# A change to a kernel

A Trainium2 kernel in raw Bass. Each change is traced through the code before it is run; then its result is given, and at the end why.

## The inputs

From the reference program:

~~~python
kernel_name = 'mk_flamingo_gated_d1_seqx_r8_ed53b6'
~~~

The reference program's inputs, by name, type and shape:

~~~text
x: float32 [32, 64, 256]
ctx_2048: float32 [32, 64, 256]
mask_BxS2_bk0: bool [32, 64]
g_xattn: float32 [1]
g_ffn: float32 [1]
L0_ffn_gate_w: float32 [16, 256]
L0_ffn_w1: float32 [16, 352, 256]
L0_ffn_w2: float32 [16, 256, 176]
L0_ffn_shared_w1: float32 [704, 256]
L0_ffn_shared_w2: float32 [256, 352]
~~~

## The kernel

This version passes the check below. Parts that the changes do not touch are left out, as marked.

~~~python
from contextlib import ExitStack
import concourse.bass as bass
from concourse import mybir
B, S, M, D = 32, 64, 64, 256
P = 128
N = B * S
T = N // P
BT = P // S
KC = D // P
G = 4
NGRP = T // G
GT = G * P
E, I, TOPK = 16, 176, 6
IC = 2
IR = I // IC
SI = 352
SC = -(-SI // P)
W1C = KC * 2 * I
ROW = D + E
U = 8
R = 4
ST = (TOPK * N + E * (P - 1)) // P
SW = -(-ST // U) * U
EPS = 1e-5
MASKED = -1e30 * D ** 0.5
# ... lines 26 to 32 stand in the diff
def sparse_block(nc, x, ctx_n, ctx_t, mask, gates, gate_w, w1, w1s, w2, w2s, consts, sel, out):
    f32, f32r, f16 = mybir.dt.float32, mybir.dt.float32r, mybir.dt.float16
    u8, i32, u32 = mybir.dt.uint8, mybir.dt.int32, mybir.dt.uint32
    ALU, ACT, AX = mybir.AluOpType, mybir.ActivationFunctionType, mybir.AxisListType
    rows_dram = nc.dram_tensor("rows_dram", (N + P, ROW), f32, kind="Internal").ap()
    sums = [nc.dram_tensor(f"sum_{k}", (N + P, D), f32, kind="Internal").ap() for k in "xy"]
    with ExitStack() as stack:
        def sem(name):
            return stack.enter_context(nc.semaphore(name))
        def allocator(s):
            return lambda name, shape, dt=f32: s.enter_context(nc.sbuf_tensor(name, shape, dt))
        sb = allocator(stack)
        W1h, W1l = sb("W1h", [P, E, KC, 2 * I], f32r), sb("W1l", [P, E, KC, 2 * I], f32r)
        const = sb("const", [P, C_END])
        gates_in, gate_tanh, half_tanh = sb("gates_in", [P, 2]), sb("gate_tanh", [P, 2]), sb("half_tanh", [P, 1])
        rows = sb("rows", [P, G, ROW])
        xTh, xTl = sb("xTh", [P, KC * GT], f32r), sb("xTl", [P, KC * GT], f32r)
        y = sb("y", [P, G, D])
        chosen = sb("chosen", [P, T, E], f16)
# ... lines 52 to 55 left out
        ones, zeros16 = sb("ones", [P, P], f16), sb("zeros16", [P, (T + 1) * E], f16)
        tiles_of, expert_of = sb("tiles_of", [P, E]), sb("expert_of", [P, 2])
        prefix = sb("prefix", [P, 2, 8 + E])
        wide = sb("wide", [P, 2, T * E])
        base = sb("base", [P, 2, E])
        places = sb("places", [P, T, 8])
        place_bits = sb("place_bits", [P, 3, T * 8], i32)
        tile_no, slot_no = sb("tile_no", [P, T, 8], f16), sb("slot_no", [P, T, 8], f16)
        first = ExitStack()
        sb = allocator(first)
# ... lines 66 to 71 stand in the diff
        Gh, Gl = gate_parts_r[:, :, 0, :], gate_parts_r[:, :, 1, :]
        raw_gate = sb("raw_gate", [P, KC, E])
        mask_words = sb("mask_words", [BT, T, P // 4], i32)
        mask_in = mask_words[:, :, :].bitcast(u8)
        any_valid, selector = sb("any_valid", [BT, T]), sb("selector", [BT, P])
# ... lines 77 to 87 stand in the diff
        act_s = sb("act_s", [P, 2, GT])
        hsh, hsl = sb("hsh", [P, SC, GT], f32r), sb("hsl", [P, SC, GT], f32r)
        zero = sb("zero", [P, ROW])
        first.close()
        HOT_BYTES = 2 * HOT * TOPK * (P + 2 * SW)
        hot = ExitStack()
        sb = allocator(hot)
        hot_slot = sb("hot_slot", [P, HOT, P, TOPK], f16)
        hot_tile01 = sb("hot_tile01", [P, HOT, SW, TOPK], f16)
        hot_tile = sb("hot_tile", [P, HOT, SW, TOPK], f16)
        hot.close()
        later = ExitStack()
        sb = allocator(later)
# ... lines 101 to 108 stand in the diff
        part = sb("part", [P, NGRP, 2, G, D])
        last.close()
        bank = stack.enter_context(nc.psum_tensor("bank", [P, 8, 512], f32))
        xnT_ps = bank[:, 0:2, :].rearrange("p b (t c n) -> p (b t) c n", t=2, c=KC)
        read_ps = bank[:, 0:2, :].rearrange("p b (t n) -> p (b t) n", t=2)
        score_ps = bank[:, 2, :].rearrange("p (t n) -> p t n", t=G)
        x2T_ps = [bank[:, b, :].rearrange("p (t c n) -> p t c n", t=2, c=KC) for b in (7, 3)]
        logit_ps = bank[:, 3, 0:G * 2 * E].rearrange("p (t q e) -> p t q e", t=G, q=2)
        outs_ps = [bank[:, b, :].rearrange("p (t n) -> p t n", t=2) for b in (3, 6)]
        gate_ps, up_ps = [bank[:, 4, :], bank[:, 6, :]], [bank[:, 5, :], bank[:, 7, :]]
        valid_ps = bank[:, 7, 0:T]
        rank_ps = bank[:, 0, 0:(T + 1) * E].rearrange("p (t e) -> p t e", e=E)
        inverse_ps = bank[:, 1, 0:SW]
        expert_ps = bank[0:1, 2, 0:P]
        gT_ps, gu_ps, hT_ps, y_ps = bank[:, 0:2, :], bank[:, 2:4, :], bank[:, 4:6, :], bank[:, 6:8, :]
# ... lines 124 to 136 stand in the diff
        rstd_made = [sem("rstd_made"), sem("rstd2_made")]
        shift_made = sem("shift_made")
        xn_made, xnT_done, xnT_made = sem("xn_made"), sem("xnT_done"), sem("xnT_made")
        scored, max_made, exp_made = sem("scored"), sem("max_made"), sem("exp_made")
        probsT_done, probsT_made, readout_done = sem("probsT_done"), sem("probsT_made"), sem("readout_done")
        x2n_made = sem("x2n_made")
        x2T_done, xTh_made, xTl_made = sem("x2T_done"), sem("xTh_made"), sem("xTl_made")
        logits_done, logits_shifted, route_exp, weights_made = (
            sem("logits_done"), sem("logits_shifted"), sem("route_exp"), sem("weights_made"))
        s_up_done, s_tanh_made, s_act_made, s_high_made, s_low_made, s_last_low_made = (
            sem("s_up_done"), sem("s_tanh_made"), sem("s_act_made"), sem("s_high_made"), sem("s_low_made"),
            sem("s_last_low_made"))
        s_down_done, s_out_made = sem("s_down_done"), sem("s_out_made")
        ranked, places_made = sem("ranked"), sem("places_made")
        hot_made, hot_scaled, hot_used = (
            sem("hot_made"), sem("hot_scaled"), sem("hot_used"))
        ids_made, expert_counted, expert_turned, expert_made = (
            sem("ids_made"), sem("expert_counted"), sem("expert_turned"), sem("expert_made"))
        vector_step, pool_step = sem("vector_step"), sem("pool_step")
        gathered = [sem(f"gathered_{k}") for k in range(R)]
        scattered = [sem(f"scattered_{k}") for k in range(R)]
        c_xT_done, c_xTh_made, c_xTl_made = sem("c_xT_done"), sem("c_xTh_made"), sem("c_xTl_made")
        c_up_done, c_tanh_made, c_gated_made, c_hidden_made = (
            sem("c_up_done"), sem("c_tanh_made"), sem("c_gated_made"), sem("c_hidden_made"))
        c_hT_done, c_hTh_made, c_hTl_made, c_down_done, c_y_made = (
            sem("c_hT_done"), sem("c_hTh_made"), sem("c_hTl_made"), sem("c_down_done"), sem("c_y_made"))
        parts_in = [sem(f"parts_in_{g}") for g in range(NGRP)]
        summed, out_stored = sem("summed"), sem("out_stored")
        block = stack.enter_context(nc.Block())
        identity = const[:, C_IDENT:C_IDENT + P]
        def wait(eng, s, value):
            if not (isinstance(value, int) and value <= 0):
                eng.wait_ge(s, value)
        def groups(eng, body):
            body(0)
            with eng.Fori(1, NGRP - 2) as n:
                body(n)
            body(NGRP - 2, front=False)
# ... lines 175 to 188 left out
        def turn_experts(eng, i, before):
            turns_made[0] += 1
            regs = [eng.alloc_register(f"expert_{turns_made[0]}_{q}") for q in range(before + U)]
            eng.load(regs, tile_expert[0:1, bass.ds(i * U - before, len(regs))])
            return {q - before: bass.RuntimeValue.of_register_unchecked(reg, min_val=0, max_val=E - 1)
                    for q, reg in enumerate(regs)}
        def high2(act, q):
            act.wait_ge(raw2_in[q % RAW2], 16 * (q // RAW2 + 1))
            nc.scalar.copy(W2h[:, 2 * q:2 * q + 2, :, :].rearrange("p e c n -> p (e c n)"),
                           raw2[:, q % RAW2, :, :].rearrange("p e n -> p (e n)")).then_inc(high2_made, 1)
        def low2(eng, engine, q):
            eng.wait_ge(high2_made, q + 1)
            at = slice(2 * q, 2 * q + 2)
            engine.tensor_tensor(W2l[:, at, :, :].rearrange("p e c n -> p (e c n)"),
                                 raw2[:, q % RAW2, :, :].rearrange("p e n -> p (e n)"),
                                 W2h[:, at, :, :].bitcast(f32).rearrange("p e c n -> p (e c n)"),
                                 ALU.subtract).then_inc(low2_made[q in BY_POOL2], 1)
# ... lines 206 to 211 left out
        def _(sp):
            def load_x(g):
                wait(sp, moments_made[0], g)
                wait(sp, x2_stored, (g - 1) * 16)
                wait(sp, x2n_made, g - 1)
                sp.dma_start(x_in[:, g % 2, :, :],
                             x[bass.ds(g * GT, GT), :].rearrange("(t p) d -> p t d", p=P)).then_inc(x_arrived, 16)
            def load_ctx(g):
                wait(sp, moments_made[1], g)
                sp.dma_start(ctxT_in[:, :, :, :], ctx_t[:, bass.ds(g * G, G), :, :]).then_inc(ctx_arrived, 16)
                sp.dma_start(ctx_in[:, :, :], ctx_n[bass.ds(g * GT, GT), :].rearrange("(t p) d -> p t d", p=P)
                             ).then_inc(ctx_arrived, 16)
            def load_piece(k, src, cols, made):
                wait(sp, low_made, made)
                sp.dma_start(raw[:, k, 0:cols], src).then_inc(raw_in[k], 16)
            def store_x2(g):
# ... lines 228 to 241 stand in the diff
                sp.dma_start(dst, src).then_inc(consts_in, 16)
            load_ctx(0)
            load_x(1)
            load_piece(0, w1s[:, 0, :], 2 * SI, 0)
            load_piece(1, w1s[:, 1, :], 2 * SI, 0)
            load_piece(2, w2s[:, :], SC * D, 0)
            for k in range(3):
                load_piece((3 + k) % 4, w1[k, :, :], W1C, k)
            sp.wait_ge(zero_made, 1)
            sp.dma_start(rows_dram[N:N + P, :], zero[:, :]).then_inc(pads_stored, 16)
            for total in sums:
# ... lines 253 to 258 stand in the diff
                    load_x(n + 2)
# ... lines 260 to 283 stand in the diff
                for a in range(2):
                    sp.dma_start(part[:, g, a, :, :],
                                 sums[a][g * GT:(g + 1) * GT, :].rearrange("(t p) d -> p t d", p=P)
                                 ).then_inc(parts_in[g], 16)
            for g in range(NGRP):
                sp.wait_ge(summed, g + 1)
                sp.dma_start(out[g * GT:(g + 1) * GT, :].rearrange("(t p) d -> p t d", p=P),
                             part[:, g, 0, :, :]).then_inc(out_stored, 16)
            sp.wait_ge(out_stored, 16 * NGRP)
        @block.tensor
        def _(pe):
# ... lines 295 to 298 left out
            def transpose_xn(g):
                pe.wait_ge(xn_made, g + 1)
                wait(pe, moments_made[1], g)
                for t in range(G):
                    for c in range(KC):
                        end = nc.tensor.transpose(xnT_ps[:, t, c, :], xn[:, t, c * P:(c + 1) * P], identity)
                end.then_inc(xnT_done, 1)
            def scores(g):
                pe.wait_ge(ctx_arrived, g * 32 + 32)
                pe.wait_ge(xnT_made, g + 1)
                for t in range(G):
                    nc.tensor.matmul(score_ps[:, t, :], selector_r[:, :],
                                     bias[:, bass.ds(g * G + t, 1), :].rearrange("b t m -> b (t m)"),
                                     start=True, stop=False)
                    for c in range(KC):
                        end = nc.tensor.matmul(score_ps[:, t, :], xnT[:, t, c, :], ctxT_in[:, t, c, :],
                                               start=False, stop=c == KC - 1)
                end.then_inc(scored, 1)
            def transpose_probs(g):
                pe.wait_ge(exp_made, g + 1)
                for t in range(G):
                    end = nc.tensor.transpose(score_ps[:, t, :], probs[:, t, :], identity)
                end.then_inc(probsT_done, 1)
            def readout(g):
                pe.wait_ge(probsT_made, g + 1)
                for t in range(G):
                    end = nc.tensor.matmul(read_ps[:, t, :], probsT[:, t, :], ctx_in[:, t, :], start=True, stop=True)
                end.then_inc(readout_done, 1)
            def transpose_x2n(g, h):
                pe.wait_ge(x2n_made, g + 1)
                wait(pe, logits_shifted, g)
                wait(pe, s_act_made, 3 * g - 1)
                for t in range(2):
                    for c in range(KC):
                        end = nc.tensor.transpose(x2T_ps[h][:, t, c, :], rows[:, 2 * h + t, c * P:(c + 1) * P], identity)
                end.then_inc(x2T_done, 1)
            def logits(g):
                pe.wait_ge(xTl_made, 2 * g + 2)
                wait(pe, s_out_made, 2 * g - 1)
# ... lines 338 to 342 left out
            def shared_up(g, c, parts=(0, 1)):
                pe.wait_ge(xTl_made, 2 * g + 2)
                if c == 1:
                    wait(pe, s_out_made, 2 * g)
                wait(pe, s_act_made, 3 * g + c - 1)
# ... lines 348 to 356 left out
            def shared_down(g, h, rows_read):
# ... lines 358 to 369 left out
                end.then_inc(s_down_done, 1)
# ... lines 371 to 381 left out
            def body(n, front=True):
# ... lines 383 to 388 left out
                if front:
# ... lines 390 to 392 left out
                if front:
# ... lines 394 to 402 left out
            n = NGRP - 1
# ... lines 404 to 407 left out
            pe.wait_ge(weights_made, NGRP)
            nc.tensor.matmul(bank[:, 0, 0:(T + 1) * E], ones[:, :], zeros16[:, :], start=True, stop=False)
            nc.tensor.matmul(bank[:, 0, 0:T * E], tri[:, :], chosen[:, :, :].rearrange("p t e -> p (t e)"),
                             start=False, stop=False)
            for t in range(T):
                later_tiles = chosen[:, t:t + 1, :].to_broadcast([P, T - t, E])
                end = nc.tensor.matmul(rank_ps[:, t + 1:T + 1, :], ones[:, :], later_tiles,
                                       start=False, stop=t == T - 1)
            end.then_inc(ranked, 1)
# ... lines 417 to 423 stand in the diff
                end.then_inc(hot_used, 1)
                if t == 1:
                    shared_down(n, 1, 2 * NGRP)
# ... lines 427 to 430 left out
            def step(j, k, i, experts):
                static = isinstance(j, int)
                def transpose_rows(j1, k1, i1):
                    pe.wait_ge(gathered[k1], i1 * 16 + 16)
                    wait(pe, c_xTl_made, j1 - 1)
                    for c in range(KC):
                        end = nc.tensor.transpose(gT_ps[:, k1 % 2, c * P:(c + 1) * P],
                                                  rows[:, k1 % R, c * P:(c + 1) * P], identity)
# ... lines 439 to 443 left out
                if not static or j < ST:
                    e = experts[k]
                    pe.wait_ge(c_xTl_made, j + 1)
                    wait(pe, c_hidden_made, j - 1)
                    for c in range(KC):
                        at = slice((k % 2) * 2 * P + c * P, (k % 2) * 2 * P + (c + 1) * P)
                        end = split_product(gu_ps[:, k % 2, 0:2 * I], xTh[:, at], xTl[:, at],
                                            W1h[:, bass.ds(e, 1), c, :].rearrange("p e n -> p (e n)"),
                                            W1l[:, bass.ds(e, 1), c, :].rearrange("p e n -> p (e n)"),
                                            c == 0, c == KC - 1)
                    end.then_inc(c_up_done, 1)
                if static and j == 1:
                    pe.wait_ge(low2_made[False], E // 2 - len(BY_POOL2))
                    pe.wait_ge(low2_made[True], len(BY_POOL2))
                if (not static) or 1 <= j <= ST:
                    k1 = (k - 1) % R
                    pe.wait_ge(c_hidden_made, j)
                    wait(pe, c_hTl_made, j - 2)
                    for c in range(IC):
                        end = nc.tensor.transpose(hT_ps[0:IR, k1 % 2, c * P:(c + 1) * P],
                                                  hidden[:, k1 % 2, c * IR:(c + 1) * IR], identity)
                    end.then_inc(c_hT_done, 1)
                if (not static) or 2 <= j <= ST + 1:
# ... lines 467 to 469 left out
                    wait(pe, c_y_made, j - 3)
                    for c in range(IC):
                        end = split_product(y_ps[:, k2 % 2, 0:D], hTh[:, k2 % 2, c, :], hTl[:, k2 % 2, c, :],
                                            W2h[:, bass.ds(e, 1), c, :].rearrange("p e n -> p (e n)"),
                                            W2l[:, bass.ds(e, 1), c, :].rearrange("p e n -> p (e n)"),
                                            c == 0, c == IC - 1)
# ... lines 476 to 478 left out
            pe.wait_ge(s_out_made, 2 * NGRP)
            slot_tiles(pe, step, lambda i: turn_experts(pe, i, 0 if isinstance(i, int) and i == 0 else R))
        @block.scalar
        def _(act):
# ... lines 483 to 492 left out
            def exp_scores(g):
                act.wait_ge(max_made, g + 1)
                for t in range(G):
                    end = nc.scalar.activation(probs[:, t, :], score_ps[:, t, :], ACT.Exp, bias=small[:, 1, t:t + 1],
                                               scale=D ** -0.5, accum_out=small[:, 2, t:t + 1])
                end.then_inc(exp_made, 1)
            def copy_probsT(g):
                act.wait_ge(probsT_done, g + 1)
                nc.scalar.copy(probsT[:, :, :].rearrange("p t n -> p (t n)"), bank[:, 2, :]).then_inc(probsT_made, 1)
            def high_x2n(g, h):
                act.wait_ge(x2T_done, 2 * g + h + 1)
                nc.scalar.copy(xTh[:, :].rearrange("p (c t n) -> p t c n", c=KC, t=G)[:, 2 * h:2 * h + 2, :, :],
                               x2T_ps[h]).then_inc(xTh_made, 1)
            def exp_logits(g):
                act.wait_ge(logits_shifted, g + 1)
                nc.scalar.activation(router[:, 0, :, :], router[:, 1, :, :], ACT.Exp).then_inc(route_exp, 1)
            def shared_tanh(g, c):
                act.wait_ge(s_up_done, 3 * g + c + 1)
                if c == 0:
                    wait(act, s_last_low_made, g)
                else:
                    wait(act, s_low_made, 2 * g + c - 1)
# ... lines 515 to 517 left out
            def shared_high(g, c):
                act.wait_ge(s_act_made, 3 * g + c + 1)
                if c == 0:
                    wait(act, s_down_done, 2 * g)
                r = srows(c)
                nc.scalar.copy(hsh[0:r, c, :], act_s[0:r, c % 2, :]).then_inc(s_high_made, 1)
            def shared_out(g, h):
                act.wait_ge(s_down_done, 2 * g + h + 1)
                wait(act, shared_stored[h], g * 16)
# ... lines 527 to 530 left out
            def high_expert(e, k, value):
                high(k, W1h[:, bass.ds(e, 1), :, :].rearrange("p e c n -> p (e c n)"), W1C, value)
# ... lines 533 to 541 left out
            high(2, W2sh[:, :, :].rearrange("p c n -> p (c n)"), SC * D, 16)
            norm_x(1)
            copy_xnT(1)
            high_expert(0, 3, 16)
            def body(n, front=True):
                def expert(k):
                    high_expert(n * 4 + 4 + k, (3 + k) % 4, n * 16 + (32 if k == 0 else 48))
                shared_tanh(n, 0)
                copy_probsT(n + 1)
                shared_high(n, 0)
                exp_logits(n)
                expert(0)
                if front:
                    norm_x(n + 2)
                shared_tanh(n, 1)
                expert(1)
                shared_tanh(n, 2)
                shared_high(n, 1)
                if front:
                    copy_xnT(n + 2)
                high_x2n(n + 1, 0)
                high_x2n(n + 1, 1)
                shared_high(n, 2)
                expert(2)
                if front:
# ... lines 567 to 577 left out
            n = NGRP - 1
            shared_tanh(n, 0)
            shared_high(n, 0)
            exp_logits(n)
# ... lines 582 to 584 left out
            def scale_hot(t):
                act.wait_ge(hot_made, t + 1)
                if t >= HOT:
                    act.wait_ge(hot_used, t - HOT + 1)
# ... lines 589 to 606 stand in the diff
                def high_rows(j1, k1):
                    act.wait_ge(c_xT_done, j1 + 1)
                    nc.scalar.copy(xTh[:, (k1 % 2) * 2 * P:(k1 % 2 + 1) * 2 * P], gT_ps[:, k1 % 2, 0:2 * P]
# ... lines 610 to 618 left out
                if (not static) or 1 <= j <= ST:
                    act.wait_ge(c_hT_done, j)
                    nc.scalar.copy(hTh[:, (k - 1) % 2, :, :], hT_ps[0:IR, (k - 1) % 2, 0:IC * P].rearrange(
                        "p (c n) -> p c n", c=IC)).then_inc(c_hTh_made, 1)
                if (not static) or 2 <= j <= ST + 1:
                    k2 = (k - 2) % R
                    act.wait_ge(c_down_done, j - 1)
                    wait(act, scattered[k2], (i * (U // R) + (k - 2) // R) * 16)
                    nc.scalar.copy(y[:, k2, :], y_ps[:, k2 % 2, 0:D]).then_inc(c_y_made, 1)
            act.wait_ge(shared_stored[0], 16 * NGRP)
            act.wait_ge(shared_stored[1], 16 * NGRP)
            slot_tiles(act, step)
        @block.vector
        def _(dve):
            def chained(ins, value):
                ins.then_inc(vector_step, 1)
                dve.wait_ge(vector_step, value)
            def chain_over():
                dve.sem_clear(vector_step)
            def x_tile(g, t):
                return x_in[:, bass.ds(g % 2, 1), t, :].rearrange("p g d -> p (g d)")
            def moments_of(k, g):
                first = 2 if k else 1
                for t in range(G):
                    end = nc.vector.bn_stats(stats[:, k, t, :],
                                             x_tile(g, t))
                chained(end, first)
                for t in range(G):
                    end = nc.vector.bn_aggr(moments[:, k, t, :], stats[:, k, t, :])
                end.then_inc(moments_made[k], 1)
                chain_over()
            def rstd_here(g, k):
                n = newton[:, k, :, :]
                dve.wait_ge(moments_made[k], g + 1)
                chained(nc.vector.tensor_scalar(n[:, 0, :], moments[:, k, :, 1], EPS, None, ALU.add), 1)
                nc.vector.tensor_scalar(n[:, 1, :], n[:, 0, :], -0.5, None, ALU.mult)
                chained(nc.vector.tensor_scalar(n[:, 2, :].bitcast(i32), n[:, 0, :].bitcast(i32), -0.5,
                                                float(0x5f3759df), ALU.mult, ALU.add), 2)
                for q, (src, dst) in enumerate(((2, 5), (5, 6), (6, 7))):
                    chained(nc.vector.tensor_tensor(n[:, 3, :], n[:, src, :], n[:, src, :], ALU.mult), 3 + 3 * q)
                    chained(nc.vector.tensor_tensor(n[:, 4, :], n[:, 3, :], n[:, 1, :], ALU.mult), 4 + 3 * q)
# ... lines 660 to 665 left out
            def norm(g, k, dst):
                dve.wait_ge(rstd_made[k], g + 1)
                for t in range(G):
                    end = nc.vector.tensor_scalar(dst[:, t, 0:D],
                                                  x_tile(g, t),
                                                  moments[:, k, t, 0:1], newton[:, k, 7, t:t + 1],
                                                  ALU.subtract, ALU.mult)
                return end
            def norm_x(g):
                norm(g, 0, xn).then_inc(xn_made, 1)
            def score_max(g):
                dve.wait_ge(scored, g + 1)
                chained(nc.vector.tensor_reduce(out=small[:, 0, :], in_=score_ps, axis=AX.X, op=ALU.max), 1)
                nc.vector.tensor_scalar(small[:, 1, :], small[:, 0, :], -(D ** -0.5), None, ALU.mult
                                        ).then_inc(max_made, 1)
                chain_over()
            def attend(g):
                dve.wait_ge(exp_made, g + 1)
                chained(nc.vector.reciprocal(small[:, 3, :], small[:, 2, :]), 1)
                chained(nc.vector.tensor_tensor(small[:, 4, :], small[:, 3, :], valid_gate[:, bass.ds(g * G, G)],
                                                ALU.mult), 2)
                chain_over()
                dve.wait_ge(readout_done, g + 1)
                for t in range(G):
                    xt = x_tile(g, t)
                    end = nc.vector.scalar_tensor_tensor(out=xt, in0=read_ps[:, t, :], scalar=small[:, 4, t:t + 1],
                                                         in1=xt, op0=ALU.mult, op1=ALU.add)
                chained(end, 1)
            def norm_x2(g):
                wait(dve, rows_stored, g * 16)
                norm(g, 1, rows).then_inc(x2n_made, 1)
            def low_x2n(g, h):
                dve.wait_ge(xTh_made, 2 * g + h + 1)
                view = [a.rearrange("p (c t n) -> p t c n", c=KC, t=G)[:, 2 * h:2 * h + 2, :, :]
# ... lines 700 to 704 left out
            def route(g):
                dve.wait_ge(logits_done, g + 1)
                chained(nc.vector.tensor_copy(router[:, 0, :, :], logit_ps[:, :, 1, :]), 1)
                chained(nc.vector.tensor_tensor(router[:, 2, :, :], logit_ps[:, :, 0, :], router[:, 0, :, :], ALU.add), 2)
                chained(nc.vector.tensor_reduce(out=rsmall[:, 0, :], in_=router[:, 2, :, :], axis=AX.X, op=ALU.max), 3)
                nc.vector.tensor_tensor(router[:, 1, :, :], router[:, 2, :, :],
                                        rsmall[:, 0, :].unsqueeze(2).to_broadcast([P, G, E]), ALU.subtract
                                        ).then_inc(logits_shifted, 1)
                dve.wait_ge(route_exp, g + 1)
                chained(nc.vector.tensor_reduce(out=rsmall[:, 1, :], in_=router[:, 0, :, :], axis=AX.X, op=ALU.add), 4)
                chained(nc.vector.reciprocal(rsmall[:, 2, :], rsmall[:, 1, :]), 5)
                chained(nc.vector.tensor_tensor(router[:, 1, :, :], router[:, 0, :, :],
                                                rsmall[:, 2, :].unsqueeze(2).to_broadcast([P, G, E]), ALU.mult), 6)
                for t in range(G):
                    end = nc.vector.max(out=top8[:, t, :], in_=router[:, 1, t, :])
                chained(end, 7)
                chained(nc.vector.memset(top8[:, :, TOPK:8], -1.0), 8)
                for t in range(G):
                    end = nc.vector.match_replace(out=router[:, 2, t, :], in_to_replace=top8[:, t, :],
                                                  in_values=router[:, 1, t, :], imm_value=-1.0)
# ... lines 725 to 730 stand in the diff
            def shared_act(g, c):
                r = srows(c)
                a = act_s[0:r, c % 2, :]
                dve.wait_ge(s_tanh_made, 3 * g + c + 1)
                chained(nc.vector.scalar_tensor_tensor(out=a, in0=a, scalar=1.0, in1=gate_ps[c % 2][0:r, :],
                                                       op0=ALU.add, op1=ALU.mult), 1)
                nc.vector.scalar_tensor_tensor(out=a, in0=a, scalar=half_tanh[0:r, :], in1=up_ps[c % 2][0:r, :],
                                               op0=ALU.mult, op1=ALU.mult).then_inc(s_act_made, 1)
                chain_over()
            def one_hots(t):
                if t >= HOT:
                    dve.wait_ge(hot_used, t - HOT + 1)
                for of, number, width in ((hot_slot, slot_no, P), (hot_tile01, tile_no, SW)):
# ... lines 744 to 749 stand in the diff
            dve.wait_ge(x_arrived, 16)
            moments_of(0, 0)
            rstd_here(0, 0)
            norm_x(0)
            def make_bias(tiles):
                nc.vector.tensor_scalar(bias[:, tiles, :], mask_in[:, tiles, :], 1.0, -MASKED, ALU.subtract, ALU.mult
# ... lines 756 to 763 left out
            moments_of(0, 1)
            score_max(0)
            dve.wait_ge(gates_made, 1)
            nc.vector.tensor_scalar(half_tanh[:, :], gate_tanh[:, 1:2], 0.5, None, ALU.mult)
            dve.wait_ge(valid_spread, 1)
            nc.vector.tensor_scalar(valid_gate[:, :], valid_ps, gate_tanh[:, 0:1], None, ALU.mult
                                    ).then_inc(valid_made, 1)
            nc.vector.memset(zero[:, :], 0.0).then_inc(zero_made, 1)
            make_bias(slice(G, T))
            nc.vector.tensor_copy(iotas[:, :, :],
                                  const[:, C_IOTA:C_IOTA + P].unsqueeze(2).to_broadcast([P, P, TOPK]))
            nc.vector.tensor_copy(tri[:, :], const[:, C_TRI:C_TRI + P])
# ... lines 776 to 779 left out
            moments_of(1, 0)
            rstd_here(0, 1)
            norm_x2(0)
# ... lines 783 to 797 stand in the diff
                shared_low(dve, nc.vector, n, 2)
                if front:
                    score_max(n + 2)
# ... lines 801 to 804 left out
            n = NGRP - 1
            shared_act(n, 0)
            route(n)
            shared_act(n, 1)
            dve.wait_ge(ranked, 1)
            over = wide[:, 0, :].rearrange("p (e k) -> p e k", e=E)
            chained(nc.vector.tensor_tensor(over, rank_ps[:, T, :].unsqueeze(2).to_broadcast([P, E, T]),
                                            const[:, C_K128:C_K128 + T].unsqueeze(1).to_broadcast([P, E, T]),
# ... lines 813 to 815 left out
            for q in range(4):
                d = 1 << q
                chained(nc.vector.tensor_tensor(prefix[:, (q + 1) % 2, 8:], prefix[:, q % 2, 8:],
                                                prefix[:, q % 2, 8 - d:8 + E - d], ALU.add), 4 + q)
            chained(nc.vector.tensor_tensor(base[:, 0, :], prefix[:, 0, 8:], tiles_of[:, :], ALU.subtract), 8)
            chained(nc.vector.tensor_scalar(base[:, 1, :], base[:, 0, :], float(P), 1.0, ALU.mult, ALU.add), 9)
            w0, w1_ = (wide[:, q, :].rearrange("p (t e) -> p t e", e=E) for q in range(2))
            chained(nc.vector.tensor_tensor(w0, rank_ps[:, 0:T, :],
                                            base[:, 1, :].unsqueeze(1).to_broadcast([P, T, E]), ALU.add), 10)
            chained(nc.vector.tensor_tensor(w1_, w0, chosen[:, :, :], ALU.mult), 11)
            for t in range(T):
# ... lines 827 to 836 left out
            chain_over()
            shared_act(n, 2)
            shared_low(dve, nc.vector, n, 2)
            dve.wait_ge(places_made, 1)
# ... lines 841 to 848 stand in the diff
                    chained(nc.vector.tensor_reduce(out=expert_of[:, 0:1], in_=prefix[:, 1, 8:], axis=AX.X,
                                                    op=ALU.add), 2)
                    nc.vector.tensor_scalar(expert_of[:, 1:2], expert_of[:, 0:1], float(E - 1), None, ALU.min
                                            ).then_inc(expert_counted, 1)
                    chain_over()
            dve.wait_ge(hot_used, T)
            chained(nc.vector.tensor_scalar(wide[:, 0, 0:SW], inverse_ps, 0.0, const[:, C_PAD:C_PAD + 1],
                                            ALU.is_equal, ALU.mult), 1)
            nc.vector.scalar_tensor_tensor(out=slot_ids[:, :], in0=inverse_ps, scalar=-1.0, in1=wide[:, 0, 0:SW],
                                           op0=ALU.add, op1=ALU.add).then_inc(ids_made, 1)
            chain_over()
# ... lines 860 to 866 stand in the diff
                static = isinstance(j, int)
                def low_rows(j1, k1):
                    dve.wait_ge(c_xTh_made, j1 + 1)
# ... lines 870 to 876 left out
                if not static or j < ST:
# ... lines 878 to 880 left out
                    nc.vector.scalar_tensor_tensor(out=g, in0=g, scalar=1.0, in1=gu_ps[:, k % 2, 0:I],
                                                   op0=ALU.add, op1=ALU.mult).then_inc(c_gated_made, 1)
                    dve.wait_ge(c_gated_made, j + 1)
                    nc.vector.scalar_tensor_tensor(out=hidden[:, k % 2, :], in0=g, scalar=rows[:, k % R, bass.ds(e + D, 1)],
                                                   in1=gu_ps[:, k % 2, I:2 * I], op0=ALU.mult, op1=ALU.mult
# ... lines 886 to 888 left out
                if (not static) or 2 <= j <= ST + 1:
                    wait(dve, scattered[(k - 2) % R], (i * (U // R) + (k - 2) // R) * 16)
                if (not static) or 1 <= j <= ST:
                    k1 = (k - 1) % 2
                    dve.wait_ge(c_hTh_made, j)
                    nc.vector.tensor_tensor(hTl[:, k1, :, :], hT_ps[0:IR, k1, 0:IC * P].rearrange("p (c n) -> p c n", c=IC),
# ... lines 895 to 899 left out
            for g in range(NGRP):
# ... lines 901 to 904 left out
        def _(pool):
            def rstd(g):
                n = newton[:, 0, :, :]
                step = [0]
                def chained(ins):
                    step[0] += 1
                    ins.then_inc(pool_step, 1)
                    pool.wait_ge(pool_step, step[0])
                pool.wait_ge(moments_made[0], g + 1)
                chained(nc.gpsimd.tensor_tensor(n[:, 0, :], moments[:, 0, :, 1], eps[:, :], ALU.add))
                nc.gpsimd.tensor_scalar(n[:, 1, :], n[:, 0, :], -0.5, None, ALU.mult)
                chained(nc.gpsimd.tensor_scalar(n[:, 2, :].bitcast(i32), n[:, 0, :].bitcast(i32), -0.5,
                                                float(0x5f3759df), ALU.mult, ALU.add))
                for src, dst in ((2, 5), (5, 6), (6, 7)):
                    chained(nc.gpsimd.tensor_tensor(n[:, 3, :], n[:, src, :], n[:, src, :], ALU.mult))
                    chained(nc.gpsimd.tensor_tensor(n[:, 4, :], n[:, 3, :], n[:, 1, :], ALU.mult))
# ... lines 921 to 924 left out
                nc.gpsimd.tensor_scalar(shift[:, :], n[:, 3, :], -1.0, None, ALU.mult).then_inc(shift_made, 1)
# ... lines 926 to 929 left out
            def low_expert(e, k, value):
                low(W1l[:, bass.ds(e, 1), :, :].rearrange("p e c n -> p (e c n)"), k,
                    W1h[:, bass.ds(e, 1), :, :].bitcast(f32).rearrange("p e c n -> p (e c n)"), W1C, value)
# ... lines 933 to 938 left out
            low(W2sl[:, :, :].rearrange("p c n -> p (c n)"), 2, W2sh[:, :, :].bitcast(f32).rearrange("p c n -> p (c n)"),
                SC * D, 3)
            for k in range(4):
                low_expert(k, (3 + k) % 4, 4 + k)
            def body(n, front=True):
                def expert(k):
                    low_expert(n * 4 + 4 + k, (3 + k) % 4, n * 4 + 8 + k)
                if front:
# ... lines 947 to 954 left out
            for c in range(2):
                shared_low(pool, nc.gpsimd, NGRP - 1, c)
            for q in BY_POOL2:
                low2(pool, nc.gpsimd, q)
            def no_wait_in_dma():
                pool.sem_inc(dma_allowed, 1)
            def gather(j, k):
                pool.wait_ge(gather_ids_made, j + 1)
                no_wait_in_dma()
                nc.gpsimd.indirect_dma_start(
                    out=rows[:, k, :], out_offset=None, in_=rows_dram,
                    in_offset=bass.IndirectOffsetOnAxis(ap=gather_ids[:, k:k + 1], axis=0),
                    bounds_check=N + P - 1).then_inc(gathered[k], 16)
            def step(j, k, i, experts):
# ... lines 969 to 972 left out
                if not static or j + AHEAD < ST:
                    wait(pool, c_hidden_made, j)
                    gather(j + AHEAD, (k + AHEAD) % R)
                if not static or j >= 3:
                    k3 = (k - 3) % R
                    wait(pool, scattered[(k - 5) % R], (i * (U // R) + (k - 5) // R + 1) * 16)
# ... lines 979 to 981 left out
                    nc.gpsimd.indirect_dma_start(
                        out=sums[k3 % 2], out_offset=bass.IndirectOffsetOnAxis(ap=scatter_ids[:, k3:k3 + 1], axis=0),
                        in_=y[:, k3, :], in_offset=None, bounds_check=N + P - 1,
                        compute_op=ALU.add).then_inc(scattered[k3], 16)
# ... lines 986 to 991 stand in the diff
            slot_tiles(pool, step)
def kernel(x, ctx_2048, mask_BxS2_bk0, g_xattn, g_ffn, L0_ffn_gate_w, L0_ffn_w1, L0_ffn_w2,
           L0_ffn_shared_w1, L0_ffn_shared_w2):
# ... lines 995 to 998 left out
    x, ctx = np.asarray(x).reshape(N, D), np.asarray(ctx_2048).reshape(N, D)
    ctx_t = c(ctx.reshape(T, P, KC, P).transpose(3, 0, 2, 1))
    mask = np.zeros((BT, T, P), np.uint8)
    bits = np.asarray(mask_BxS2_bk0).view(np.uint8).reshape(T, BT, M)
# ... lines 1003 to 1006 left out
    gate_w = c(np.asarray(L0_ffn_gate_w).T.reshape(KC, P, E).transpose(1, 0, 2))
    w1 = c(np.asarray(L0_ffn_w1).reshape(E, 2 * I, KC, P).transpose(0, 3, 2, 1).reshape(E, P, W1C))
    w1s = c(np.asarray(L0_ffn_shared_w1).reshape(2 * SI, KC, P).transpose(2, 1, 0))
    w2 = c(np.asarray(L0_ffn_w2).reshape(E, D, IC, IR).transpose(3, 0, 2, 1).reshape(IR, E, IC * D))
    w2s = np.concatenate([np.asarray(L0_ffn_shared_w2).T, np.zeros((SC * P - SI, D), f)])
    w2s = c(w2s.reshape(SC, P, D).transpose(1, 0, 2).reshape(P, SC * D))
# ... lines 1013 to 1017 left out
    consts[:, C_K128:C_K128 + T] = P * np.arange(T)[None, :]
    consts[:, C_ID1:C_ID1 + T] = P * np.arange(T)[None, :] + n[:, None] + 1
    consts[:, C_PAD] = N + 1 + n
    sel = c(np.repeat(np.eye(BT, dtype=f), S, axis=1))
    arrays = {"x": x, "ctx_n": ctx, "ctx_t": ctx_t, "mask": mask, "gates": gates, "gate_w": gate_w,
              "w1": w1, "w1s": w1s, "w2": w2, "w2s": w2s, "consts": consts, "sel": sel}
# ... lines 1024 to 1026 left out
    out = nc.dram_tensor("out", (N, D), mybir.dt.float32, kind="ExternalOutput").ap()
    sparse_block(nc, out=out, **args)
    r = run_bass_kernel_spmd(nc, [{"in_" + k: c(a) for k, a in arrays.items()}], core_ids=[0])
    return r.results[0]["out"].reshape(B, S, D)
~~~

## The check

Each version is built for the chip and then run in the instruction-level simulator with its race detector on. The run must end, and the outputs must be finite and agree with the reference within bounds. A version can fail by a data race, a semaphore race, a deadlock, NaN or inf, wrong values, a read of memory that it has not written, or a refusal by the build. The simulator fills memory that was never written with NaN and refuses most reads of bytes that still belong to an earlier tile. The race detector takes semaphore waits and drains, with what follows from them, as order. Queue order serves between TensorE's matmuls and transposes, except in the row-tile case below; on another engine it does not order a compute instruction's write after an earlier compute instruction's read, whatever the distance. It also counts as data races, when nothing orders them, two engines on one PSUM bank and 32-partition quadrant, reads included; two matmuls from different row tiles of one tiling mode into one bank and quadrant; and two Pool instructions in which different Q7 cores both read or both write the same 16 partitions, the cores being counted from each operand's start partition. A wait on an engine's compute instruction covers its earlier compute instructions. Most reads of SBUF or PSUM bytes last written under another tensor's name are refused, padding included.

## Change 1, to the kernel above

~~~diff
--- before.py
+++ after.py
@@ -26,7 +26,7 @@
 AHEAD = 3
 C_IDENT, C_IOTA, C_TRI, C_K128, C_ID1, C_PAD, C_END = 0, 128, 256, 384, 400, 416, 417
 RAW2 = 3
-BY_POOL2 = (1, 3, 5)
+BY_POOL2 = (0, 1, 2, 3)
 HOT = 4
 def srows(c):
     return min(P, SI - c * P)
@@ -66,6 +66,8 @@
         RAWC = max(W1C, SC * D)
         raw = sb("raw", [P, 4, RAWC])
         ctx_in, ctxT_in = sb("ctx_in", [P, G, D]), sb("ctxT_in", [P, G, KC, P])
+        xn, xnT = sb("xn", [P, G, D]), sb("xnT", [P, G, KC, P])
+        probs, probsT = sb("probs", [P, G, P]), sb("probsT", [P, G, P])
         W1sh, W1sl = sb("W1sh", [P, KC, 2 * SI], f32r), sb("W1sl", [P, KC, 2 * SI], f32r)
         W2sh, W2sl = sb("W2sh", [P, SC, D], f32r), sb("W2sl", [P, SC, D], f32r)
         gate_parts_r = sb("gate_parts_r", [P, KC, 2, E], f32r)
@@ -77,11 +79,9 @@
         bias, selector_r = sb("bias", [BT, T, P], f32r), sb("selector_r", [BT, P], f32r)
         valid_gate = sb("valid_gate", [P, T])
         x_in = sb("x_in", [P, 2, G, D])
-        xn, xnT = sb("xn", [P, G, D]), sb("xnT", [P, G, KC, P])
         stats, moments = sb("stats", [P, 2, G, 6]), sb("moments", [P, 2, G, 2])
         newton, eps, shift = sb("newton", [P, 2, 8, G]), sb("eps", [P, G]), sb("shift", [P, G])
         small = sb("small", [P, 8, G])
-        probs, probsT = sb("probs", [P, G, P]), sb("probsT", [P, G, P])
         router = sb("router", [P, 3, G, E])
         rsmall = sb("rsmall", [P, 4, G])
         top8 = sb("top8", [P, G, 8])
@@ -101,8 +101,8 @@
         gated, hidden = sb("gated", [P, 2, I]), sb("hidden", [P, 2, I])
         hTh, hTl = sb("hTh", [IR, 2, IC, P], f32r), sb("hTl", [IR, 2, IC, P], f32r)
         sb("hot_rest", [P, HOT_BYTES // 4 - 4 * I - 4 * IC * P])
+        raw2 = sb("raw2", [IR, RAW2, 2, IC * D])
         W2h, W2l = sb("W2h", [IR, E, IC, D], f32r), sb("W2l", [IR, E, IC, D], f32r)
-        raw2 = sb("raw2", [IR, RAW2, 2, IC * D])
         later.close()
         last = ExitStack()
         sb = allocator(last)
@@ -124,13 +124,15 @@
         consts_in, x_arrived, ctx_arrived = sem("consts_in"), sem("x_arrived"), sem("ctx_arrived")
         raw_in = [sem(f"raw_in_{k}") for k in range(4)]
         raw2_in = [sem(f"raw2_in_{k}") for k in range(RAW2)]
-        x2_stored, rows_stored, pads_stored = sem("x2_stored"), sem("rows_stored"), sem("pads_stored")
+        x2_stored, rows_stored, weights_stored, pads_stored = (
+            sem("x2_stored"), sem("rows_stored"), sem("weights_stored"), sem("pads_stored"))
         shared_stored = [sem("shared_stored_0"), sem("shared_stored_1")]
         gates_made, valid_reduced, valid_spread, valid_made, bias_made, routing_consts, zero_made, gate_parts = (
             sem("gates_made"), sem("valid_reduced"), sem("valid_spread"), sem("valid_made"), sem("bias_made"),
             sem("routing_consts"), sem("zero_made"), sem("gate_parts"))
         high_made, low_made = sem("high_made"), sem("low_made")
         gather_ids_made, scatter_ids_made = sem("gather_ids_made"), sem("scatter_ids_made")
+        x_seen = sem("x_seen")
         dma_allowed = sem("dma_allowed")
         high2_made, low2_made = sem("high2_made"), [sem("low2_by_vector"), sem("low2_by_pool")]
         moments_made = [sem("moments_made"), sem("moments2_made")]
@@ -228,14 +230,26 @@
                 sp.wait_ge(moments_made[1], g + 1)
                 sp.dma_start(sums[0][bass.ds(g * GT, GT), :].rearrange("(t p) d -> p t d", p=P),
                              x_in[:, g % 2, :, :]).then_inc(x2_stored, 16)
-            def store_rows(g):
+            def store_x2n(g):
+                sp.wait_ge(x2n_made, g + 1)
+                sp.dma_start(rows_dram[bass.ds(g * GT, GT), 0:D].rearrange("(t p) d -> p t d", p=P),
+                             rows[:, :, 0:D]).then_inc(rows_stored, 16)
+            def store_weights(g):
                 sp.wait_ge(weights_made, g + 1)
-                sp.dma_start(rows_dram[bass.ds(g * GT, GT), :].rearrange("(t p) d -> p t d", p=P),
-                             rows[:, :, :]).then_inc(rows_stored, 16)
+                sp.dma_start(rows_dram[bass.ds(g * GT, GT), D:ROW].rearrange("(t p) d -> p t d", p=P),
+                             rows[:, :, D:ROW]).then_inc(weights_stored, 16)
             def store_shared(g, h):
                 sp.wait_ge(s_out_made, 2 * g + h + 1)
                 sp.dma_start(sums[1][bass.ds(g * GT + h * 2 * P, 2 * P), :].rearrange("(t p) d -> p t d", p=P),
                              y[:, 2 * h:2 * h + 2, :]).then_inc(shared_stored[h], 16)
+            def second_weights(pieces):
+                sp.wait_ge(moments_made[1], NGRP)
+                for q in pieces:
+                    if q >= RAW2:
+                        before = q - RAW2
+                        pool = before in BY_POOL2
+                        sp.wait_ge(low2_made[pool], sum((p in BY_POOL2) == pool for p in range(before + 1)))
+                    sp.dma_start(raw2[:, q % RAW2, :, :], w2[:, 2 * q:2 * q + 2, :]).then_inc(raw2_in[q % RAW2], 16)
             load_x(0)
             for dst, src in ((const[:, :], consts), (mask_words[:, :, :], mask), (selector[:, :], sel),
                              (gates_in[:, :], gates), (raw_gate[:, :, :], gate_w)):
@@ -253,6 +267,7 @@
                 sp.dma_start(total[N:N + P, :], zero[:, 0:D]).then_inc(pads_stored, 16)
             load_ctx(1)
             store_x2(0)
+            store_x2n(0)
             load_piece(2, w1[3, :, :], W1C, 3)
             def body(n):
                 if n + 2 < NGRP:
@@ -260,24 +275,20 @@
                 for k in range(4):
                     sp.wait_ge(low_made, n * 4 + 4 + k)
                     sp.dma_start(raw[:, (3 + k) % 4, 0:W1C], w1[n * 4 + 4 + k, :, :]).then_inc(raw_in[(3 + k) % 4], 16)
-                store_rows(n)
                 store_x2(n + 1)
                 if n + 2 < NGRP:
                     load_ctx(n + 2)
+                store_x2n(n + 1)
+                store_weights(n)
                 store_shared(n, 0)
                 store_shared(n, 1)
             for n in range(NGRP - 1):
                 body(n)
-            store_rows(3)
+            second_weights(range(RAW2))
+            store_weights(NGRP - 1)
             store_shared(3, 0)
             store_shared(3, 1)
-            sp.wait_ge(s_down_done, 2 * NGRP)
-            for q in range(E // 2):
-                if q >= RAW2:
-                    before = q - RAW2
-                    pool = before in BY_POOL2
-                    sp.wait_ge(low2_made[pool], sum((p in BY_POOL2) == pool for p in range(before + 1)))
-                sp.dma_start(raw2[:, q % RAW2, :, :], w2[:, 2 * q:2 * q + 2, :]).then_inc(raw2_in[q % RAW2], 16)
+            second_weights(range(RAW2, E // 2))
             for k in range(R):
                 sp.wait_ge(scattered[k], 16 * len(range(k, ST, R)))
             for g in range(NGRP):
@@ -417,7 +428,10 @@
             shared_up(n, 2)
             shared_down(n, 0, 2 * NGRP)
             for t in range(T):
-                pe.wait_ge(hot_scaled, t + 1)
+                if t % 2:
+                    pe.wait_ge(hot_made, t + 1)
+                else:
+                    pe.wait_ge(hot_scaled, t // 2 + 1)
                 for r in range(TOPK):
                     end = nc.tensor.matmul(inverse_ps, hot_slot[:, t % HOT, :, r], hot_tile[:, t % HOT, :, r],
                                            start=t == 0 and r == 0, stop=t == T - 1 and r == TOPK - 1)
@@ -589,18 +603,16 @@
                 nc.scalar.activation(hot_tile[:, t % HOT, :, :], hot_tile01[:, t % HOT, :, :], ACT.Copy,
                                      scale=const[:, C_ID1 + t:C_ID1 + t + 1]).then_inc(hot_scaled, 1)
             scale_hot(0)
-            scale_hot(1)
             shared_out(n, 0)
             scale_hot(2)
             shared_out(n, 1)
-            for t in range(3, T):
+            for t in range(4, T, 2):
                 scale_hot(t)
                 if t == 6:
                     act.wait_ge(expert_turned, 1)
                     nc.scalar.copy(tile_expert[:, :], expert_ps[:, 0:SW]).then_inc(expert_made, 1)
-                if t >= 6 and t % 2 == 0:
-                    high2(act, t // 2 - 3)
-            for q in range(T // 2 - 3, E // 2):
+                high2(act, t // 2 - 2)
+            for q in range(T // 2 - 2, E // 2):
                 high2(act, q)
             def step(j, k, i, experts):
                 static = isinstance(j, int)
@@ -725,6 +737,7 @@
                 chained(end, 9)
                 now = chosen[:, bass.ds(g * G, G), :]
                 chained(nc.vector.tensor_scalar(now, router[:, 2, :, :], 0.0, None, ALU.is_lt), 10)
+                wait(dve, weights_stored, g * 16)
                 nc.vector.scalar_tensor_tensor(out=rows[:, :, D:ROW], in0=router[:, 1, :, :], scalar=half_tanh[:, :],
                                                in1=now, op0=ALU.mult, op1=ALU.mult).then_inc(weights_made, 1)
                 chain_over()
@@ -744,6 +757,11 @@
                     end = nc.vector.tensor_tensor(of[:, t % HOT, :, :], iotas[:, 0:width, :],
                                                   number[:, t, 0:TOPK].unsqueeze(1).to_broadcast([P, width, TOPK]),
                                                   ALU.is_equal)
+                if t % 2:
+                    chained(end, 1)
+                    end = nc.vector.tensor_scalar(hot_tile[:, t % HOT, :, :], hot_tile01[:, t % HOT, :, :],
+                                                  const[:, C_ID1 + t:C_ID1 + t + 1], None, ALU.mult)
+                    chain_over()
                 end.then_inc(hot_made, 1)
             def ids(ring, j1, k1, made):
                 nc.vector.tensor_copy(ring[:, k1:k1 + 1], slot_ids[:, bass.ds(j1, 1)]).then_inc(made, 1)
@@ -783,15 +801,15 @@
             def body(n, front=True):
                 if front:
                     dve.wait_ge(x_arrived, n * 16 + 48)
+                    dve.sem_inc(x_seen, 1)
+                    moments_of(0, n + 2)
                 shared_act(n, 0)
-                if front:
-                    moments_of(0, n + 2)
-                route(n)
                 attend(n + 1)
                 moments_of(1, n + 1)
                 rstd_here(n + 1, 1)
                 norm_x2(n + 1)
                 shared_act(n, 1)
+                route(n)
                 shared_act(n, 2)
                 low_x2n(n + 1, 0)
                 low_x2n(n + 1, 1)
@@ -841,8 +859,6 @@
             dve.wait_ge(low_made, 3 + E)
             for t in range(T):
                 one_hots(t)
-                if t in (9, 13):
-                    low2(dve, nc.vector, (t - 9) // 2)
                 if t == 1:
                     chained(nc.vector.tensor_scalar(prefix[:, 1, 8:], prefix[:, 0, 8:], const[:, C_ID1:C_ID1 + 1],
                                                     None, ALU.is_lt), 1)
@@ -860,7 +876,7 @@
             dve.wait_ge(ids_made, 1)
             for q in range(AHEAD + 1):
                 ids(gather_ids, q, q, gather_ids_made)
-            for q in (4, 6, 7):
+            for q in range(len(BY_POOL2), E // 2):
                 low2(dve, nc.vector, q)
             dve.wait_ge(expert_made, 1)
             def step(j, k, i, experts):
@@ -986,6 +1002,7 @@
             pool.wait_ge(ids_made, 1)
             pool.wait_ge(pads_stored, 16 * 3)
             pool.wait_ge(rows_stored, 16 * NGRP)
+            pool.wait_ge(weights_stored, 16 * NGRP)
             pool.wait_ge(x2_stored, 16 * NGRP)
             for h in range(2):
                 pool.wait_ge(shared_stored[h], 16 * NGRP)
~~~

### Trace

1. The hunks in order.
- `BY_POOL2` becomes `(0, 1, 2, 3)`: it decides who runs `low2` and the counts on `low2_made`.
- `xn`, `xnT`, `probs`, `probsT` move up, behind `ctxT_in`, in scope `first`.
- `raw2` is allocated before `W2h`, `W2l` in scope `later`.
- New semaphores `weights_stored`, `x_seen`.
- SP: `store_rows` splits into `store_x2n` (columns 0:256, waits `x2n_made`) and `store_weights` (256:272, waits `weights_made`). `second_weights` waits `moments_made[1] >= 4` in place of `s_down_done >= 8`; pieces 0 to 2 go before `store_weights(3)`.
- PE: odd t waits `hot_made`, even t waits `hot_scaled`.
- ACT: `scale_hot` for even t only; `high2` starts at t = 4.
- DVE: a `weights_stored` wait in `route`; an odd-t scaling in `one_hots`; `moments_of(0, n + 2)` first with `sem_inc(x_seen)`; `route(n)` later; `low2` for q = 4 to 7 after `ids`.
- Pool: waits `weights_stored >= 64`.

2. Constants: N = 2048, T = 16, NGRP = 4, ST = (12288 + 2032) // 128 = 111, SW = 112, W1C = 704, SC = 3, RAWC = 768. HOT_BYTES = 2·4·6·(128 + 224) = 16896. In `later`, `gated` and `hidden` take 2816 bytes, `hTh` and `hTl` 4096, `hot_rest` (4224 − 704 − 1024)·4 = 9984; the sum is 16896. The scopes close and reopen, so offsets count from one base. The same tensors are allocated, so totals do not change.

3. Offsets per partition after the change.
- `first`: `raw` 0 to 12288, `ctx_in` to 16384, `ctxT_in` to 20480, `xn` to 24576, `xnT` to 28672, `probs` to 30720, `probsT` to 32768, `W1sh` to 38400, `W1sl` to 44032, `W2sh` to 47104, `W2sl` to 50176, then the gate parts, mask, `bias` (8192), `x_in` (8192), `router`, `act_s`, `hsh`, `hsl`.
- `later`: `raw2` is 3·2·512·4 = 12288 bytes, 16896 to 29184. `W2h` is 32768 bytes, 29184 to 61952, 4096 per q. `W2l` follows.

4. Does the early `raw2` load land on live bytes? It covers `ctxT_in`, `xn`, `xnT` and 512 bytes of `probs`. SP waits `moments_made[1] >= 4`, incremented by `moments_of(1, 3)`, which follows `attend(3)` with its `dve.wait_ge(readout_done, g + 1)`. The readout waited `probsT_made`, which waited `probsT_done`; `transpose_probs(3)` was the last reader of `probs` and came after `exp_made`, `max_made` and `scored`. `scores(3)` waited `xnT_made`, behind `transpose_xn(3)`. The chain of waits orders all four old tensors before the load.

5. Does `high2` overwrite live bytes? Before, `W2h` was written only after a load gated by `s_down_done >= 8`; that SP wait is removed. Now q = 0 writes 29184 to 33280, reaching `W1sh`; q = 3 writes 41472 to 45568, reaching `W2sh`; q = 4 covers `W2sh`, `W2sl`. The first `high2(act, 0)` comes at t = 4, after `shared_out(n, 1)`, which holds `act.wait_ge(s_down_done, 2 * g + h + 1)` = 8 for g = 3, h = 1. That covers the last `shared_down` and, as a wait on a PE instruction covers earlier ones, every `shared_up`. `scale_hot(4)` also waits `hot_made >= 5`, covering DVE's last `route`, `shared_act` and `shared_low`. Pool's `shared_low(…, c)` writes `hsl`, consumed by `shared_down`, whose waits are left out. `x_in` near 59 KiB is read by `store_x2(3)`; q = 7 depends on a load that waits on SP behind `store_x2(3)`, and `low2` writes of `W2l` from 61952 cover it as well. Issue order is not completion of a DMA, so this place returns in step 6.

6. What orders `store_x2(3)` before writes over `x_in`? After `W2sl` at 50176: `gate_parts_r` 256, `raw_gate` 128, `mask_words` 2048, `any_valid` 64, `selector` 512, `bias` 8192, `selector_r` 512, `valid_gate` 64 give 61952. So `x_in` spans 61952 to 70144, which corrects step 5: `W2h` ends just before it, and `W2l` starts on it. `low2` q = 0 (Pool) writes 61952 to 66048, slot 0 of `x_in`; q = 1 writes 66048 to 70144, slot 1. Slot 0 last held group 2, read by `store_x2(2)`; slot 1 held group 3, read by `store_x2(3)`. Both increment only `x2_stored`. The printed waits on it: `load_x(g)` with `(g - 1) * 16`, last at g = 3, value 32, covering stores 0 and 1; and `pool.wait_ge(x2_stored, 16 * NGRP)`, which stands after `for q in BY_POOL2: low2(pool, nc.gpsimd, q)`. `low2` waits only `high2_made >= q + 1`, behind `raw2_in`, whose DMA was issued later on SP. The Trainium skill, "DMA: Bandwidth & Descriptors", states that completion is not FIFO per issuing engine and only the completion semaphore orders DMAs. Before the change `W2h` began at 16896 and `W2l` at 49664, with `x_in` at 55808 to 64000, so pieces 1 (53760 to 57856, Pool) and 3 overlapped `x_in` as well. That passing version had `store_rows` after the loads in the same way, with `rows_stored` waits on later DMAs; this suggests the check takes some such chain, or a wait in lines left out, as order. The new code offers similar later DMAs: `store_x2n(3)` and `store_shared(3, h)` follow `store_x2(3)`, yet only `raw2_in` lies in Pool's chain. The printed lines do not close this.

7. Does the DVE reorder deadlock? Body n: `norm_x2(n + 1)` waits `rows_stored >= (n + 1)·16`. `store_x2n(0)` is in the prologue; `store_x2n(n + 1)` in SP body n needs `x2n_made >= n + 2`, made by that `norm_x2`. `route(n)` waits `weights_stored >= 16n`, from `store_weights(n − 1)`, which waits for `route(n − 1)`. On ACT, `exp_logits(n)` waits `logits_shifted >= n + 1`, now made after `shared_act(n, 1)` on DVE. `shared_act(n, 1)` waits `s_tanh_made >= 3n + 2`, made by `shared_tanh(n, 1)`. The ACT body runs `shared_tanh(n, 0)`, `copy_probsT`, `shared_high(n, 0)`, `exp_logits(n)`, `expert(0)`, `norm_x`, and only then `shared_tanh(n, 1)`; no hunk reorders it. At n = 0: ACT blocks at `logits_shifted >= 1`; DVE blocks at `s_tanh_made >= 2`; only `route` increments the first and only ACT the second. The cycle holds on every schedule in the first trip.

8. Does anything fail before the cycle closes? DVE reaches `norm_x2(1)`, which overwrites `rows[:, :, 0:D]`. `transpose_x2n(0, h)` reads those columns. Formerly `rows_stored` followed `weights_made`, hence the logits and transposes. Now `rows_stored >= 16` follows only `x2n_made >= 1`. Other chains: `shared_act(0, 0)` waits `s_tanh_made >= 1`, behind `s_up_done`, behind `shared_up` with `xTl_made >= 2`, behind `x2T_done >= 2`. The read is ordered before the write. `moments_of(0, 2)` overwrites `moments[:, 0]`; it formerly followed `shared_act(0, 0)`, whose `s_tanh_made >= 1` covers ACT's earlier `norm_x(1)`. It now comes before. The only wait is `x_arrived >= 48`; `load_x(2)` waits `moments_made[0] >= 2`, `x2_stored >= 16`, `x2n_made >= 1`. None of these derives from `norm_x(1)`. Pool's `rstd(1)` reads these moments. ACT's `norm_x` body is left out, but its shift-and-scale form needs only `newton` and `shift`; Pool's reads of `moments[:, 0]` remain. `x2n_made >= 1` is DVE's own `norm_x2(0)`, which waits `rstd_made[1]`, made on DVE. So `bn_aggr` of group 2 is unordered against Pool's `rstd(1)` reads, unless omitted prologue lines 783 onward or 801 to 804 hold a wait; SP body 0 opens with `load_x(2)`, adding none.

9. The later counts agree: `hot_scaled` reaches 8 = 14 // 2 + 1; `high2` runs q = 0 to 5 in the loop, then 6, 7; each `low2_made` reaches 4.

10. Two candidates. The cycle of step 7 is certain, and its waits are printed. The race of step 8 occurs earlier, at the head of DVE body 0, before the cycle closes, and no printed line orders the `bn_aggr` write after Pool's read of `moments[:, 0]`; the detector works from waits, so it would report on any schedule. The forecast is the data race, with deadlock next.

Verdict before the run: it fails with a data race (chance of passing: 2 in 100).

### Result

The version deadlocked.

~~~text
DeadlockException: Deadlock detected!
simulate(): machine quiescent with 20 timeline(s) still parked — deadlock:
  core 0 I-103: parked on SemWait { wait: SyncWait { sync_type: semaphore, id: 154, ant_name: Some("weights_made"), wait_mode: sem_ge_imm, wait_value: Some(1), wait_reg: None }, receive_overhead_ns: 0 }
  core 0 I-2338: parked on SemWait { wait: SyncWait { sync_type: semaphore, id: 152, ant_name: Some("logits_shifted"), wait_mode: sem_ge_imm, wait_value: Some(1), wait_reg: None }, receive_overhead_ns: 8 }
  core 0 I-2987: parked on SemWait { wait: SyncWait { sync_type: semaphore, id: 156, ant_name: Some("s_tanh_made"), wait_mode: sem_ge_imm, wait_value: Some(2), wait_reg: None }, receive_overhead_ns: 7 }
[cut]
~~~

## Trying a fix

Step 7 found it. In the first trip I-2338 is `exp_logits(0)` on `logits_shifted` 1, and I-2987 is `shared_act(0, 1)` on `s_tanh_made` 2. I-103, `store_weights(0)` on `weights_made` 1, follows. Moving `exp_logits` behind `shared_tanh(n, 1)` matches DVE's late `route(n)`.

~~~diff
--- before.py
+++ after.py
@@ -564,9 +564,9 @@
                 copy_probsT(n + 1)
                 shared_high(n, 0)
-                exp_logits(n)
                 expert(0)
                 if front:
                     norm_x(n + 2)
                 shared_tanh(n, 1)
+                exp_logits(n)
                 expert(1)
                 shared_tanh(n, 2)
~~~

ACT then makes `s_tanh_made` 3n + 2 before it waits for `route(n)`, and `route_exp` before `shared_tanh(n, 2)`, so both engines agree. No count or space changes. The hidden race of step 8 is the risk: `attend(1)` needs `max_made` 2, so `score_max(1)` likely stands in the left-out prologue and covers Pool's `rstd(1)`. The left-out PE order and the early weight loads weigh less. A pass is likelier than not. Chance of passing: 75 in 100.

The patched version passed the check.

The pass confirms that the wait cycle was the fault and shows no second fault behind it; the patched version was not run on a chip. The patch cures it: `route(n)` stays late, and `exp_logits(n)` gives up its place ahead of `expert(0)` and `norm_x(n + 2)`. The cover from `score_max(1)` was a guess at left-out lines, and no run tested it alone. Moving `route(n)` back ahead of `shared_act(n, 1)` would also break the cycle, but it would take back that part of the change.

## Why change 1 failed

The rule comes from the code: each engine issues its block in program order and stops at an unmet `wait_ge`, so the orders of engines that exchange semaphores must not close a cycle of waits. In the kernel before the change `route(n)` ran ahead of `shared_act(n, 1)`, so `logits_shifted` was raised without `shared_tanh(n, 1)`. A chip would hang too; the Trainium skill, "Debugging Trainium Hangs", lists an unsatisfiable set of semaphore waits as a cause of hangs.

The trace in hindsight. Step 7 found the cycle with the right values; step 10 ranked it below a race resting on omitted lines. Step 8 says "`bn_aggr` of group 2 is unordered against Pool's `rstd(1)` reads, unless omitted prologue lines … hold a wait". Lines 783 to 797 are printed in the diff and are the start of the loop body; the omitted lines are 801 to 804. `attend(1)` in the first trip needs `exp_made` 2, hence `max_made` 2, so `score_max(1)` likely stands in DVE's left-out prologue, where its wait on `scored` 2 reaches back to `norm_x(1)` and likely to `rstd(1)`. Step 10's "would report on any schedule" therefore did not follow. The patched version keeps `moments_of(0, n + 2)` at the head and passed.

Step 6 also errs: `store_rows(3)` came before the `raw2` loads, not after. Its old offsets are wrong too: before the change `x_in` lay 12288 bytes lower, at 49664 to 57856, not 55808 to 64000, so `W2l` began on it then as well, and pieces 0 (DVE) and 1 (Pool) overlapped it, not 1 and 3.

Its "only `raw2_in` lies in Pool's chain" misses a wait. `shared_out(3, h)` holds `wait(act, shared_stored[h], g * 16)`, value 48, ahead of each `high2`, and `low2` waits for `high2_made`. That value counts `store_shared(2, h)`, which SP issues after `store_x2(3)`. Within one ring a later packet's write comes after an earlier packet's read, so this wait covers the reads of `x_in` where both stores use the same rings, as their 128 partitions make likely.

To carry over. When a diff moves a call in one raw Bass engine's loop body, run the first trip against the unchanged body of every engine that it reaches through semaphores, directly or by way of another engine. A wait cycle shown wholly by printed lines ranks above a race that depends on lines left out.
